# A change to a kernel

A Trainium2 kernel in Tile. Each change is traced through the code before it is run; then its result is given, and at the end why.

## The inputs

From the reference program:

~~~python
kernel_name = 'mk_cond_resid_d1_seqx_r2_f48a25'
_drawn_inputs = setup_inputs
def setup_inputs(seed: int=0):
    np.random.seed(seed)
    _w = jnp.asarray
    def _rec_inputs():
        import jax
        import jax.numpy as jnp
        _rk = jax.random.key(seed)
        x = -7.109e-05 + 0.9999 * jax.random.normal(jax.random.fold_in(_rk, 1), (128, 128, 512), jnp.float32)
        _lenS = 128 - jax.random.randint(jax.random.fold_in(_rk, 7), (128,), 0, max(1, 128 // 4) + 1, jnp.int32)
        _lenS2 = 128 - jax.random.randint(jax.random.fold_in(_rk, 8), (128,), 0, max(1, 128 // 4) + 1, jnp.int32)
        itok_B_0_8 = jax.random.randint(jax.random.fold_in(_rk, 11), (128,), 0, 9, jnp.int32)
        return (x, itok_B_0_8)
    x, itok_B_0_8 = _rec_inputs()
    def _L0_cond_setup():
        import jax, jax.numpy as jnp
        import numpy as np
        LN_EPS = 1e-05
        key = jax.random.key(seed)
        ks = jax.random.split(key, 8)
        B, S, H, A, L = (32, 1024, 512, 128, 10)
        return {'hidden_states': jax.random.normal(ks[0], (B, S, H), dtype=jnp.float32), 'language_ids': jax.random.randint(ks[1], (B,), 0, L, dtype=jnp.int64), 'W1': jax.random.normal(ks[2], (L, H, A), dtype=jnp.float32) * (1.0 / np.sqrt(H)), 'b1': jnp.zeros((L, A), dtype=jnp.float32), 'W2': jax.random.normal(ks[3], (L, A, H), dtype=jnp.float32) * (1.0 / np.sqrt(A)), 'b2': jnp.zeros((L, H), dtype=jnp.float32), 'gamma': jnp.ones((L, H), dtype=jnp.float32), 'beta': jnp.zeros((L, H), dtype=jnp.float32)}
    _L0_cond_all = _L0_cond_setup()
    _L0_cond_in = {k: v for k, v in _L0_cond_all.items() if k in ('W1', 'b1', 'W2', 'b2', 'gamma', 'beta')}
    del _L0_cond_all
    return {'x': x, 'itok_B_0_8': itok_B_0_8, 'L0_cond_W1': _L0_cond_in['W1'], 'L0_cond_b1': _L0_cond_in['b1'], 'L0_cond_W2': _L0_cond_in['W2'], 'L0_cond_b2': _L0_cond_in['b2'], 'L0_cond_gamma': _L0_cond_in['gamma'], 'L0_cond_beta': _L0_cond_in['beta']}
def setup_inputs(seed=0):
    import zlib
    import numpy as np
    out = dict(_drawn_inputs(seed))
    spreads = {'L0_cond_b1': (0.0, 0.1),
     'L0_cond_b2': (0.0, 0.1),
     'L0_cond_gamma': (1.0, 0.2),
     'L0_cond_beta': (0.0, 0.1)}
    factors = {}
    for name, (base, spread) in spreads.items():
        noise = np.random.default_rng([zlib.crc32(name.encode()), seed]).standard_normal(out[name].shape)
        drawn = base * np.exp(spread * noise) if base else spread * noise
        out[name] = jnp.asarray(drawn.astype(out[name].dtype))
    for name, factor in factors.items():
        out[name] = (out[name] * factor).astype(out[name].dtype)
    return out
~~~

## The kernel

This version passes the check below.

~~~python
from contextlib import ExitStack
import concourse.bass as bass
import concourse.tile as tile
from concourse import mybir
from concourse.masks import make_identity
from concourse._compat import with_exitstack
FP = mybir.dt.float32
BF = mybir.dt.bfloat16
I32 = mybir.dt.int32
AF = mybir.ActivationFunctionType
ALU = mybir.AluOpType
ET = mybir.EngineType
PSUM = bass.MemoryType.PSUM
P = 128
G = 4
EPS = 1e-5
BY_ID = 40
RING = 7
U = 2
@with_exitstack
def cond_resid_kernel(ctx: ExitStack, tc: tile.TileContext, x, itok, W1, b1, W2, b2, gamma, beta, out):
    nc = tc.nc
    B, S, H = x.shape
    L, _, A = W1.shape
    KC = H // P
    NG = B // G
    assert S == P and A == P and B % G == 0 and H % P == 0
    behind = mybir.DependencyInfo(mybir.DependencyClass.NoSync, mybir.DependencyReason.DATA)
    last = {}
    def keep(ins):
        engine = ins.ins.engine
        if engine in last:
            tc.add_manual_dep(ins.ins, last[engine], behind, reason="kept order")
        last[engine] = ins.ins.name
        return ins
    const = ctx.enter_context(tc.tile_pool(name="const", bufs=1))
    xp = ctx.enter_context(tc.tile_pool(name="xp", bufs=4))
    rp = ctx.enter_context(tc.tile_pool(name="rp", bufs=4))
    op = ctx.enter_context(tc.tile_pool(name="op", bufs=5))
    tp = ctx.enter_context(tc.tile_pool(name="tp", bufs=2))
    wp = ctx.enter_context(tc.tile_pool(name="wp", bufs=RING))
    st = ctx.enter_context(tc.tile_pool(name="st", bufs=6))
    p_x = ctx.enter_context(tc.tile_pool(name="p_x", bufs=1, space=PSUM))
    p_h = ctx.enter_context(tc.tile_pool(name="p_h", bufs=1, space=PSUM))
    p_s = ctx.enter_context(tc.tile_pool(name="p_s", bufs=1, space=PSUM))
    p_y = ctx.enter_context(tc.tile_pool(name="p_y", bufs=5, space=PSUM))
    xs = {}
    E = B - 5
    def load_x(g):
        t = xp.tile([P, G, H], FP, tag="x", name=f"x_{g}")
        keep(nc.sync.dma_start(out=t, in_=x[g * G : (g + 1) * G].rearrange("b s h -> s b h")))
        xs[g] = t
    def xb(b):
        return xs[b // G][:, b % G, :]
    rows = rp.tile([P, H], FP, tag="r", name="rows")
    b1r = const.tile([L, A], FP, name="b1r")
    w1 = const.tile([P, L, KC, A], FP, name="w1")
    w2 = const.tile([P, L * H], FP, name="w2")
    beta_b = const.tile([P, L * H], FP, name="beta_b")
    gamma_b = const.tile([P, L * H], FP, name="gamma_b")
    b2_b = const.tile([P, L * H], FP, name="b2_b")
    for g in range(3):
        xs[g] = xp.tile([P, G, H], FP, tag="x", name=f"x_{g}")
    def load_part(lo, hi):
        dst = xs[lo // G][:, lo % G : lo % G + hi - lo, :]
        keep(nc.sync.dma_start(out=dst, in_=x[lo:hi].rearrange("b s h -> s b h")))
    lang = const.tile([L, B + 1], I32, name="lang")
    keep(nc.sync.dma_start(out=lang[:, 0:B], in_=itok.rearrange("(o b) -> o b", o=1).to_broadcast([L, B])))
    keep(nc.scalar.dma_start(out=rows[0:L, :], in_=gamma))
    load_part(0, 1)
    keep(nc.scalar.dma_start(out=rows[L : 2 * L, :], in_=b2))
    load_part(1, 2)
    keep(nc.scalar.dma_start(out=b2_b[0:1, :], in_=b2.rearrange("(o l) h -> o (l h)", o=1)))
    load_part(2, 4)
    beta_rows = rp.tile([P, H], FP, tag="r", name="beta_rows")
    nc.gpsimd.memset(beta_rows, 0.0)
    for q in range(4):
        keep(nc.sync.dma_start(out=beta_rows[32 * q : 32 * q + L, :], in_=beta))
    keep(nc.scalar.dma_start(out=b1r, in_=b1))
    warm = const.tile([P, 1], FP, name="warm")
    keep(nc.vector.memset(warm, 1.0))
    keep(nc.scalar.activation(warm, warm, AF.Abs_reciprocal_sqrt))
    def load_w1(k):
        keep(
            nc.sync.dma_start(out=w1[:, :, k, :], in_=W1[:, k * P : (k + 1) * P, :].rearrange("l p a -> p l a"))
        )
    ones = const.tile([P, P], BF, name="ones")
    nc.gpsimd.memset(ones, 1.0)
    ident = const.tile([P, P], FP, name="ident")
    make_identity(nc, ident)
    weight = const.tile([L, B + 1], I32, name="weight")
    nc.gpsimd.iota(weight, [[-16, B + 1]], base=16 * B, channel_multiplier=-1)
    nc.gpsimd.iota(lang[:, B : B + 1], [[0, 1]], base=0, channel_multiplier=1)
    count = const.tile([L, L + 1], FP, name="count")
    nc.gpsimd.iota(count[:, 0:L], [[1, L]], base=0, channel_multiplier=0, allow_small_or_imprecise_dtypes=True)
    nc.gpsimd.iota(count[:, L : L + 1], [[0, 1]], base=0, channel_multiplier=1, allow_small_or_imprecise_dtypes=True)
    own = count[:, L : L + 1]
    eps = const.tile([P, 1], FP, name="eps")
    nc.gpsimd.memset(eps, EPS)
    R = 2 * L
    parts = const.tile([P, H], BF, name="parts")
    keep(nc.vector.memset(parts.bitcast(mybir.dt.uint32), 0))
    pick = const.tile([96, R], BF, name="pick")
    both = st.tile([P, R], FP, tag="both", name="both", bufs=1)[:96, :]
    keep(nc.vector.tensor_tensor(both, ident[:96, 0:R], ident[:96, 32 : 32 + R], ALU.add))
    keep(nc.vector.tensor_tensor(pick, both, ident[:96, 64 : 64 + R], ALU.add))
    keep(nc.vector.tensor_scalar(pick[:, 0:L], pick[:, 0:L], -0.5, None, ALU.mult))
    lids, w1s = {}, {}
    wrap = st.tile([L, B], I32, tag="wrap", name="wrap", bufs=1)
    keep(nc.vector.tensor_scalar(wrap, lang[:, 0:B], 0, L, ALU.is_lt, ALU.mult))
    keep(nc.vector.tensor_tensor(lang[:, 0:B], lang[:, 0:B], wrap, ALU.add))
    keep(nc.vector.tensor_scalar(lang[:, 0:B], lang[:, 0:B], 0, L - 1, ALU.max, ALU.min))
    seen = st.tile([L, B + 1], FP, tag="seen", name="seen", bufs=1)
    first = st.tile([L, 1], FP, tag="first", name="first", bufs=1)
    rank = st.tile([L, 1], FP, tag="rank", name="rank", bufs=1)
    above = st.tile([L, L], FP, tag="above", name="above", bufs=1)
    place = st.tile([L, L], FP, tag="place", name="place", bufs=1)
    own_of = st.tile([L, B], FP, tag="own", name="own_of", bufs=1)
    slots = const.tile([1, L + B], I32, name="slots")
    keep(nc.vector.scalar_tensor_tensor(seen, lang, own, weight, ALU.is_equal, ALU.mult))
    keep(nc.vector.tensor_reduce(first, seen, mybir.AxisListType.X, ALU.max))
    left = rp.tile([P, H], FP, tag="r", name="left")
    def rank_languages():
        order = p_s.tile([P, H], FP, tag="s", name="order")
        keep(nc.tensor.matmul(order[:L, 0:L], lhsT=first.to_broadcast([L, L]), rhs=ident[:L, :L], start=True, stop=True))
        keep(nc.vector.tensor_copy(parts[0:R, :], rows[0:R, :]))
        keep(nc.vector.tensor_scalar(above, order[:L, 0:L], first, None, ALU.is_gt, ALU.add, accum_out=rank))
        keep(nc.vector.tensor_scalar(own_of, lang[:, 0:B], own, None, ALU.is_equal))
        keep(nc.vector.tensor_scalar(place, count[:, 0:L], rank, None, ALU.is_equal))
        keep(nc.tensor.matmul(order[:1, L : 2 * L], lhsT=own, rhs=place, start=True, stop=True))
        keep(nc.tensor.matmul(order[:1, 2 * L : 2 * L + B], lhsT=rank, rhs=own_of, start=True, stop=True))
        keep(nc.vector.tensor_tensor(left[32 : 32 + R, :], rows[0:R, :], parts[0:R, :], ALU.subtract))
        keep(nc.vector.tensor_copy(slots, order[:1, L : 2 * L + B]))
    def rest_of_parts():
        keep(nc.vector.tensor_copy(parts[32 : 32 + R, :], left[32 : 32 + R, :]))
        keep(nc.vector.tensor_tensor(left[64 : 64 + R, :], left[32 : 32 + R, :], parts[32 : 32 + R, :], ALU.subtract))
        keep(nc.vector.tensor_copy(parts[64 : 64 + R, :], left[64 : 64 + R, :]))
    def values(src, engine, top):
        loads, vals = nc.values_load_multi_w_load_instructions(
            src,
            engines=[engine],
            min_val=0,
            max_val=top,
            skip_runtime_bounds_check_because="clamped, or counted, on the chip to 0..L-1 above",
        )
        for ins in loads:
            keep(ins)
        return vals
    def lid(b, engine):
        g = b // G
        if (g, engine) not in lids:
            lids[g, engine] = values(lang[0:1, g * G : (g + 1) * G], engine, L - 1)
        return lids[g, engine][b % G]
    def slot(b):
        if b < L:
            if ("slot", b) not in lids:
                lids["slot", b] = values(slots[0:1, L + b : L + b + 1], ET.PE, b)
            v = lids["slot", b]
            return v[0] if isinstance(v, (tuple, list)) else v
        g = b // G
        if ("slots", g) not in lids:
            lids["slots", g] = values(slots[0:1, L + g * G : L + (g + 1) * G], ET.PE, L - 1)
        return lids["slots", g][b % G]
    def load_by_id(b):
        w1s[b] = wp.tile([P, KC, A], FP, tag="w1s", name=f"w1s_{b}")
        src = W1[bass.ds(lid(b, ET.SP), 1)].rearrange("o (p k) a -> p (o k a)", k=KC)
        keep(nc.sync.dma_start(out=w1s[b].rearrange("p k a -> p (k a)"), in_=src))
    perm = []
    def load_slot(j):
        if j == 0:
            v = lid(0, ET.SP)
        else:
            if not perm:
                perm.extend(values(slots[0:1, 1:L], ET.SP, L - 1))
            v = perm[j - 1]
        src = W2[bass.ds(v, 1)].rearrange("o a h -> a (o h)")
        keep(nc.sync.dma_start(out=w2[:, j * H : (j + 1) * H], in_=src))
    load_by_id(0)
    load_slot(0)
    load_by_id(1)
    load_by_id(2)
    b1T = const.tile([P, L], FP, name="b1T")
    def transpose_b1():
        b1p = p_h.tile([P, P], FP, tag="h", name="b1p")
        keep(nc.tensor.transpose(b1p[:, :L], b1r, ident[:L, :L]))
        keep(nc.vector.tensor_copy(b1T, b1p[:, :L]))
    def spread_gamma(r):
        row = p_y.tile([P, H], FP, tag="y", name=f"row_{r}")
        pick_r = pick[:, r : r + 1].to_broadcast([96, P])
        keep(nc.tensor.matmul(row, lhsT=pick_r, rhs=parts[:96, :], start=True, stop=True))
        keep(nc.scalar.copy(gamma_b[:, r * H : (r + 1) * H], row))
    def spread_beta(lo, hi):
        for r in range(lo, hi):
            keep(nc.vector.stream_shuffle(beta_b[:, r * H : (r + 1) * H], beta_rows, [r] * 32))
    def spread_b2(lo, hi):
        cols = slice(lo * H, hi * H)
        keep(nc.gpsimd.partition_broadcast(b2_b[:, cols], b2_b[0:1, cols]))
    xT, hT, rs, os, ys, ssqs, nmeans, rstds = {}, {}, {}, {}, {}, {}, {}, {}
    phs, pxs, sums = {}, {}, {}
    def b2_by_matmul(b):
        return b < 4 or b == B - 1
    def b2_by_vector(b):
        return 8 <= b < B - 8 and (b % 4 == 1 if b < 24 else b % 16 in (1, 6, 11) or b % 32 == 30)
    def stage_w1(b):
        w1s[b] = wp.tile([P, KC, A], FP, tag="w1s", name=f"w1s_{b}")
        src = w1.rearrange("p l k a -> p (l k a)")[:, bass.ds(lid(b, ET.Activation) * (KC * A), KC * A)]
        keep(nc.scalar.copy(w1s[b].rearrange("p k a -> p (k a)"), src))
    def transpose_x(b):
        pxs[b] = p_x.tile([P, KC, P], FP, tag="xT", name=f"pxT_{b}")
        for k in range(KC):
            if b < BY_ID:
                cols = xb(b).rearrange("s (p k) -> s k p", k=KC)[:, k, :]
            else:
                cols = xb(b)[:, k * P : (k + 1) * P]
            keep(nc.tensor.transpose(pxs[b][:, k, :], cols, ident))
    def copy_xT(b):
        xT[b] = tp.tile([P, KC, P], FP, tag="xT", name=f"xT_{b}")
        keep(nc.scalar.copy(xT[b], pxs.pop(b)))
    def add_b2(b):
        if not b2_by_matmul(b) and not b2_by_vector(b):
            rs[b] = rp.tile([P, H], FP, tag="r", name=f"r_{b}")
            v = lid(b, ET.Pool)
            keep(nc.gpsimd.tensor_tensor(rs[b], xb(b), b2_b[:, bass.ds(v * H, H)], ALU.add))
    def add_beta(b):
        g, j = divmod(b, 2)
        if j == 0:
            os[g] = op.tile([P, 2, H], FP, tag="o", name=f"o_{g}")
        v = lid(b, ET.Pool)
        keep(nc.gpsimd.tensor_tensor(os[g][:, j, :], xb(b), beta_b[:, bass.ds(v * H, H)], ALU.add))
    def down(b):
        phs[b] = p_h.tile([P, P], FP, tag="h", name=f"ph_{b}")
        for k in range(KC):
            keep(
                nc.tensor.matmul(
                    phs[b], lhsT=w1s[b][:, k, :], rhs=xT[b][:, k, :], start=(k == 0), stop=(k == KC - 1)
                )
            )
        del xT[b], w1s[b]
    def relu(b):
        hT[b] = tp.tile([P, P], FP, tag="hT", name=f"hT_{b}", bufs=6)
        keep(nc.scalar.activation(hT[b], phs.pop(b), AF.Relu, bias=b1T[:, bass.ds(lid(b, ET.Activation), 1)]))
    def up(b):
        v = slot(b)
        ys[b] = p_y.tile([P, H], FP, tag="y", name=f"py_{b}")
        m = b2_by_matmul(b)
        if m:
            pick_b = pick[:, bass.ds(lid(b, ET.PE) + L, 1)].to_broadcast([96, P])
            keep(nc.tensor.matmul(ys[b], lhsT=pick_b, rhs=parts[:96, :], start=True, stop=False))
        keep(nc.tensor.matmul(ys[b], lhsT=hT[b], rhs=w2[:, bass.ds(v * H, H)], start=not m, stop=True))
        del hT[b]
    def col(tiles, b):
        return tiles[b // 2][:, b % 2 : b % 2 + 1]
    def vector_b2(b):
        if b2_by_vector(b):
            v = lid(b, ET.DVE)
            keep(nc.vector.tensor_tensor(ys[b], ys[b], b2_b[:, bass.ds(v * H, H)], ALU.add))
    def residual(b):
        r = rs.pop(b) if b in rs else xb(b)
        if b % 2 == 0:
            sums[b // 2] = st.tile([P, 2], FP, tag="sum", name=f"sum_{b // 2}")
        keep(
            nc.vector.scalar_tensor_tensor(ys[b], ys[b], 1.0, r, ALU.mult, ALU.add, accum_out=col(sums, b))
        )
    def negative_means(g):
        nmeans[g] = st.tile([P, 2], FP, tag="nmean", name=f"nmean_{g}")
        keep(
            nc.vector.scalar_tensor_tensor(
                nmeans[g], sums[g], -1.0 / H, ys[2 * g][:, 0:2], ALU.mult, ALU.bypass
            )
        )
    def scalar_means(g):
        nmeans[g] = st.tile([P, 2], FP, tag="nmean", name=f"nmean_{g}")
        keep(nc.scalar.activation(nmeans[g], sums[g], AF.Copy, scale=-1.0 / H))
    def square(b):
        g, j = divmod(b, 2)
        if j == 0:
            ssqs[g] = st.tile([P, 2], FP, tag="ssq", name=f"ssq_{g}")
        sq = tp.tile([P, H], FP, tag="sq", name=f"sq_{b}")
        keep(
            nc.scalar.activation(
                sq, ys[b], AF.Square, bias=col(sums, b), scale=-float(H), accum_out=col(ssqs, b)
            )
        )
    H3 = float(H) ** 3
    def root(ssq, t):
        keep(nc.scalar.activation(t, ssq, AF.Abs_reciprocal_sqrt, bias=eps, scale=1.0 / H3))
    def newton(n, ssq, t, u):
        if n == 1:
            keep(nc.vector.scalar_tensor_tensor(u, ssq, EPS * H3, t, ALU.add, ALU.mult))
        else:
            keep(nc.vector.scalar_tensor_tensor(u, u, 1.0 / H3, t, ALU.mult, ALU.mult))
    def newton_3(rstd, t, u):
        keep(nc.vector.scalar_tensor_tensor(rstd, u, -3.0, t, ALU.add, ALU.mult))
    parts_of = {}
    def of_pair(g):
        if g not in parts_of:
            parts_of[g] = p_s.tile([P, 2], FP, tag="s", name=f"root_{g}"), st.tile([P, 2], FP, tag="part", name=f"part_{g}")
        return parts_of[g]
    def deviation(g):
        root(ssqs[g], of_pair(g)[0])
    def rstd(g, n):
        t, u = of_pair(g)
        if n < 3:
            newton(n, ssqs[g], t, u)
        else:
            rstds[g] = st.tile([P, 2], FP, tag="rstd", name=f"rstd_{g}")
            newton_3(rstds[g], t, u)
            del ssqs[g], parts_of[g]
    def scale(b):
        v = lid(b, ET.DVE)
        keep(
            nc.vector.scalar_tensor_tensor(
                ys[b], ys[b], col(nmeans, b), gamma_b[:, bass.ds(v * H, H)], ALU.add, ALU.mult
            )
        )
    def finish(b):
        g, j = divmod(b, 2)
        o = os[g][:, j, :]
        keep(
            nc.vector.scalar_tensor_tensor(o, ys.pop(b), rstds[g][:, j : j + 1], o, ALU.mult, ALU.add)
        )
    def store(g):
        keep(nc.sync.dma_start(out=out[2 * g : 2 * g + 2].rearrange("b s h -> s b h"), in_=os.pop(g)))
        del rstds[g]
    def on(b):
        return 0 <= b < B
    shifts = {}
    def of_one(b):
        if -b not in parts_of:
            pool, tag = {E + 3: (p_h, "h"), E + 4: (p_x, "xT")}.get(b, (p_s, "s"))
            parts_of[-b] = pool.tile([P, 1], FP, tag=tag, name=f"root_of_{b}"), st.tile([P, 1], FP, tag="part", name=f"part_of_{b}")
        return parts_of[-b]
    def rstd_of(b, n):
        t, u = of_one(b)
        if n < 3:
            newton(n, ssqs[b], t, u)
        else:
            rstds[b] = st.tile([P, 1], FP, tag="rstd", name=f"rstd_{b}")
            newton_3(rstds[b], t, u)
    def deviation_of(b):
        ssqs[b] = st.tile([P, 1], FP, tag="ssq", name=f"ssq_{b}")
        sq = tp.tile([P, H], FP, tag="sq", name=f"sq_{b}")
        keep(nc.scalar.activation(sq, ys[b], AF.Square, bias=col(sums, b), scale=-float(H), accum_out=ssqs[b]))
        root(ssqs[b], of_one(b)[0])
    def rstd_col(b):
        return rstds[b] if b > E else rstds[b // 2][:, b % 2 : b % 2 + 1]
    def shift(b):
        shifts[b] = st.tile([P, 1], FP, tag="shift", name=f"shift_{b}")
        keep(nc.vector.tensor_scalar(shifts[b], col(nmeans, b), rstd_col(b), None, ALU.mult))
    def by_pool(b, scaled, cols=slice(0, H)):
        n = rp.tile([P, H], FP, tag="r", name=f"n_{b}")[:, cols]
        bias = 0.0 if scaled else shifts[b]
        keep(nc.scalar.activation(n, ys[b][:, cols], AF.Identity, bias=bias, scale=rstd_col(b)))
        if not scaled:
            keep(nc.gpsimd.tensor_tensor(n, n, gamma_b[:, bass.ds(lid(b, ET.Pool) * H, H)], ALU.mult))
        o = os[b // 2][:, b % 2, cols]
        keep(nc.gpsimd.tensor_tensor(o, n, o, ALU.add))
    def store_last(b, engine=nc.sync, cols=slice(0, H)):
        keep(engine.dma_start(out=out[b][:, cols], in_=os[b // 2][:, b % 2, cols]))
    def finish_cols(b, cols=slice(0, H)):
        o = os[b // 2][:, b % 2, cols]
        keep(nc.vector.scalar_tensor_tensor(o, ys[b][:, cols], rstd_col(b), o, ALU.mult, ALU.add))
    def tail(b):
        p = E // 2
        residual(b)
        if b == E + 1:
            rstd(p, 1)
            scale(E - 1)
            rstd(p, 2)
            finish(E - 2)
            store(p - 1)
            rstd(p, 3)
            deviation_of(b)
            shift(E)
            by_pool(E, False)
        elif b == E + 2:
            rstd_of(b - 1, 1)
            negative_means(b // 2)
            rstd_of(b - 1, 2)
            finish_cols(E - 1)
            store_last(E - 1)
            rstd_of(b - 1, 3)
            store_last(E)
            deviation_of(b)
        elif b == E + 3:
            left, right = slice(0, H // 2), slice(H // 2, H)
            few, most = slice(0, H // 4), slice(H // 4, H)
            shift(b - 2)
            by_pool(b - 2, False)
            residual(b + 1)
            rstd_of(b - 1, 1)
            scale(b - 1)
            negative_means(b // 2)
            rstd_of(b - 1, 2)
            deviation_of(b)
            scale(b)
            rstd_of(b - 1, 3)
            rstd_of(b, 1)
            deviation_of(b + 1)
            rstd_of(b, 2)
            finish_cols(b - 1, most)
            by_pool(b - 1, True, few)
            store_last(b - 2, nc.scalar)
            store_last(b - 1, nc.scalar)
            rstd_of(b, 3)
            rstd_of(b + 1, 1)
            finish_cols(b)
            store_last(b)
            rstd_of(b + 1, 2)
            scale(b + 1)
            rstd_of(b + 1, 3)
            for cols in (left, right):
                finish_cols(b + 1, cols)
                store_last(b + 1, nc.sync, cols)
    def spin(n, width):
        idle = p_s.tile([P, H], FP, tag="s", name="idle")
        for _ in range(n):
            keep(
                nc.tensor.matmul(
                    idle[:, :width], lhsT=ones, rhs=ones[:, 0:1].to_broadcast([P, width]), start=True, stop=True
                )
            )
    spin(7, H)
    rank_languages()
    def x_turn(b):
        transpose_x(b)
        copy_xT(b)
    def ahead(n):
        if n == 3:
            load_slot(1)
            load_part(4, 6)
        elif n == 5:
            load_part(6, 8)
        elif n == 7:
            load_part(8, 10)
        elif n == 9:
            load_part(10, 12)
        load_by_id(n)
        if 3 < n < L + 2:
            load_slot(n - 2)
    x_turn(0)
    transpose_b1()
    rest_of_parts()
    x_turn(1)
    spread_b2(0, L // 2)
    spread_b2(L // 2, L)
    spread_gamma(0)
    spread_gamma(1)
    spread_beta(0, 2)
    spread_beta(2, 4)
    down(0)
    relu(0)
    spread_gamma(2)
    spread_gamma(3)
    spread_beta(4, 6)
    x_turn(2)
    for n in range(3, RING + 1):
        ahead(n)
    up(0)
    down(1)
    relu(1)
    spread_gamma(4)
    spread_gamma(5)
    spread_beta(6, 8)
    spread_beta(8, 10)
    for i in range(3, B + U):
        b = i - U - 1
        if b > G and b % G == 2 and b // G + 3 < NG:
            load_x(b // G + 3)
        if i == 6:
            load_x(3)
        if i in (16, 21, 26, 31):
            load_w1((i - 16) // 5)
        if on(i):
            transpose_x(i)
        if b <= E:
            add_b2(b + 2)
            add_beta(b)
        if on(i - 1):
            down(i - 1)
        if i + RING - 2 < BY_ID:
            ahead(i + RING - 2)
        if i < 5:
            for r in (2 * i, 2 * i + 1):
                spread_gamma(r)
        if on(i):
            copy_xT(i)
        if b == 2:
            scalar_means(0)
            deviation(0)
        if on(i - 1):
            relu(i - 1)
        if BY_ID <= i + 1 and on(i + 1):
            stage_w1(i + 1)
        if on(i - U):
            up(i - U)
        g, half = divmod(b, 2)
        p = g - 1
        mine, old = 0 <= p < B // 2, 0 <= p - 1 < B // 2
        if b == E:
            add_b2(b + 3)
            add_beta(b + 1)
            add_b2(b + 4)
            for n in range(b + 2, B):
                add_beta(n)
        if b > E:
            tail(b)
        elif half == 0:
            if on(b):
                vector_b2(b)
                residual(b)
                square(b)
            if mine:
                scale(2 * p)
                rstd(p, 1)
            if old:
                finish(2 * p - 1)
                store(p - 1)
        else:
            if on(b):
                vector_b2(b)
            if mine:
                rstd(p, 2)
            if on(b):
                residual(b)
                square(b)
            if mine:
                rstd(p, 3)
                scale(2 * p + 1)
            if mine:
                finish(2 * p)
        if 0 < g and b <= E and half == 1:
            scalar_means(g)
            deviation(g)
        for n, engine in ((i + 3, ET.Activation), (b + 1, ET.DVE), (b + 5, ET.Pool)):
            if on(n):
                lid(n, engine)
        if on(i - U + 3):
            slot(i - U + 3)
_INS = [
    "x",
    "itok_B_0_8",
    "L0_cond_W1",
    "L0_cond_b1",
    "L0_cond_W2",
    "L0_cond_b2",
    "L0_cond_gamma",
    "L0_cond_beta",
]
_OUTS = [((128, 128, 512), "float32")]
def kernel(**inputs):
    import numpy as _np
    import concourse.bacc as _bacc
    import concourse.tile as _tile
    from concourse import mybir as _mybir
    from concourse.bass_utils import run_bass_kernel_spmd as _run
    nc = _bacc.Bacc("TRN2", target_bir_lowering=False, num_devices=1)
    arrays, args = {}, []
    for name in _INS:
        a = _np.ascontiguousarray(inputs[name])
        arrays[f"in_{name}_dram"] = a
        args.append(nc.dram_tensor(f"in_{name}_dram", a.shape, _mybir.dt.from_np(a.dtype), kind="ExternalInput").ap())
    for i, (shape, dtype) in enumerate(_OUTS):
        dt = _mybir.dt.from_np(_np.dtype(dtype))
        args.append(nc.dram_tensor(f"out_{i}_dram", shape, dt, kind="ExternalOutput").ap())
    with _tile.TileContext(nc) as tc:
        cond_resid_kernel(tc, *args)
    r = _run(nc, [arrays], core_ids=[0])
    got = tuple(r.results[0][f"out_{i}_dram"] for i in range(len(_OUTS)))
    return got[0]
~~~

## The check

Each version is built for the chip and then run in the instruction-level simulator with its race detector on. The run must end, and the outputs must be finite and agree with the reference within bounds. A version can fail by a data race, a semaphore race, a deadlock, NaN or inf, wrong values, a read of memory that it has not written, or a refusal by the build. The simulator fills memory that was never written with NaN and refuses most reads of bytes that still belong to an earlier tile. Tile gives a tile its slot at its first write; tiles of one tag take their slots in the order in which the code first writes them, while other ready work may be reordered; a deadlock over slots is found when the kernel is built. The race detector takes semaphore waits and drains, with what follows from them, as order. Queue order serves between TensorE's matmuls and transposes, except in the row-tile case below; on another engine it does not order a compute instruction's write after an earlier compute instruction's read, whatever the distance. It also counts as data races, when nothing orders them, two engines on one PSUM bank and 32-partition quadrant, reads included; two matmuls from different row tiles of one tiling mode into one bank and quadrant; and two Pool instructions in which different Q7 cores both read or both write the same 16 partitions, the cores being counted from each operand's start partition. A wait on an engine's compute instruction covers its earlier compute instructions. Most reads of SBUF or PSUM bytes last written under another tensor's name are refused, padding included.

## Change 1, to the kernel above

~~~diff
--- before.py
+++ after.py
@@ -66,16 +66,13 @@
         keep(nc.sync.dma_start(out=dst, in_=x[lo:hi].rearrange("b s h -> s b h")))
     lang = const.tile([L, B + 1], I32, name="lang")
     keep(nc.sync.dma_start(out=lang[:, 0:B], in_=itok.rearrange("(o b) -> o b", o=1).to_broadcast([L, B])))
-    keep(nc.scalar.dma_start(out=rows[0:L, :], in_=gamma))
+    keep(nc.scalar.dma_start(out=rows[0:L, :], in_=beta))
     load_part(0, 1)
-    keep(nc.scalar.dma_start(out=rows[L : 2 * L, :], in_=b2))
+    keep(nc.scalar.dma_start(out=rows[L : 2 * L, :], in_=gamma))
     load_part(1, 2)
+    keep(nc.scalar.dma_start(out=rows[2 * L : 3 * L, :], in_=b2))
+    load_part(2, 4)
     keep(nc.scalar.dma_start(out=b2_b[0:1, :], in_=b2.rearrange("(o l) h -> o (l h)", o=1)))
-    load_part(2, 4)
-    beta_rows = rp.tile([P, H], FP, tag="r", name="beta_rows")
-    nc.gpsimd.memset(beta_rows, 0.0)
-    for q in range(4):
-        keep(nc.sync.dma_start(out=beta_rows[32 * q : 32 * q + L, :], in_=beta))
     keep(nc.scalar.dma_start(out=b1r, in_=b1))
     warm = const.tile([P, 1], FP, name="warm")
     keep(nc.vector.memset(warm, 1.0))
@@ -97,14 +94,14 @@
     own = count[:, L : L + 1]
     eps = const.tile([P, 1], FP, name="eps")
     nc.gpsimd.memset(eps, EPS)
-    R = 2 * L
+    R = 3 * L
     parts = const.tile([P, H], BF, name="parts")
     keep(nc.vector.memset(parts.bitcast(mybir.dt.uint32), 0))
     pick = const.tile([96, R], BF, name="pick")
     both = st.tile([P, R], FP, tag="both", name="both", bufs=1)[:96, :]
     keep(nc.vector.tensor_tensor(both, ident[:96, 0:R], ident[:96, 32 : 32 + R], ALU.add))
     keep(nc.vector.tensor_tensor(pick, both, ident[:96, 64 : 64 + R], ALU.add))
-    keep(nc.vector.tensor_scalar(pick[:, 0:L], pick[:, 0:L], -0.5, None, ALU.mult))
+    keep(nc.vector.tensor_scalar(pick[:, L : 2 * L], pick[:, L : 2 * L], -0.5, None, ALU.mult))
     lids, w1s = {}, {}
     wrap = st.tile([L, B], I32, tag="wrap", name="wrap", bufs=1)
     keep(nc.vector.tensor_scalar(wrap, lang[:, 0:B], 0, L, ALU.is_lt, ALU.mult))
@@ -119,22 +116,23 @@
     slots = const.tile([1, L + B], I32, name="slots")
     keep(nc.vector.scalar_tensor_tensor(seen, lang, own, weight, ALU.is_equal, ALU.mult))
     keep(nc.vector.tensor_reduce(first, seen, mybir.AxisListType.X, ALU.max))
-    left = rp.tile([P, H], FP, tag="r", name="left")
+    def upper(t, lo):
+        return t[lo : lo + R, :].bitcast(BF)[:, 1 : 2 * H : 2]
     def rank_languages():
         order = p_s.tile([P, H], FP, tag="s", name="order")
         keep(nc.tensor.matmul(order[:L, 0:L], lhsT=first.to_broadcast([L, L]), rhs=ident[:L, :L], start=True, stop=True))
-        keep(nc.vector.tensor_copy(parts[0:R, :], rows[0:R, :]))
+        keep(nc.vector.tensor_tensor(rows[32 : 32 + R, :], rows[0:R, :], upper(rows, 0), ALU.subtract))
         keep(nc.vector.tensor_scalar(above, order[:L, 0:L], first, None, ALU.is_gt, ALU.add, accum_out=rank))
         keep(nc.vector.tensor_scalar(own_of, lang[:, 0:B], own, None, ALU.is_equal))
         keep(nc.vector.tensor_scalar(place, count[:, 0:L], rank, None, ALU.is_equal))
+        keep(nc.vector.tensor_tensor(parts[64 : 64 + R, :], rows[32 : 32 + R, :], upper(rows, 32), ALU.subtract))
+        keep(nc.scalar.copy(parts[0:R, :], upper(rows, 0)))
+        keep(nc.scalar.copy(parts[32 : 32 + R, :], upper(rows, 32)))
+        return order
+    def place_languages(order):
         keep(nc.tensor.matmul(order[:1, L : 2 * L], lhsT=own, rhs=place, start=True, stop=True))
         keep(nc.tensor.matmul(order[:1, 2 * L : 2 * L + B], lhsT=rank, rhs=own_of, start=True, stop=True))
-        keep(nc.vector.tensor_tensor(left[32 : 32 + R, :], rows[0:R, :], parts[0:R, :], ALU.subtract))
         keep(nc.vector.tensor_copy(slots, order[:1, L : 2 * L + B]))
-    def rest_of_parts():
-        keep(nc.vector.tensor_copy(parts[32 : 32 + R, :], left[32 : 32 + R, :]))
-        keep(nc.vector.tensor_tensor(left[64 : 64 + R, :], left[32 : 32 + R, :], parts[32 : 32 + R, :], ALU.subtract))
-        keep(nc.vector.tensor_copy(parts[64 : 64 + R, :], left[64 : 64 + R, :]))
     def values(src, engine, top):
         loads, vals = nc.values_load_multi_w_load_instructions(
             src,
@@ -184,14 +182,20 @@
         b1p = p_h.tile([P, P], FP, tag="h", name="b1p")
         keep(nc.tensor.transpose(b1p[:, :L], b1r, ident[:L, :L]))
         keep(nc.vector.tensor_copy(b1T, b1p[:, :L]))
-    def spread_gamma(r):
+    def spread(r, copier):
+        t = (beta_b, gamma_b)[r // L]
         row = p_y.tile([P, H], FP, tag="y", name=f"row_{r}")
         pick_r = pick[:, r : r + 1].to_broadcast([96, P])
         keep(nc.tensor.matmul(row, lhsT=pick_r, rhs=parts[:96, :], start=True, stop=True))
-        keep(nc.scalar.copy(gamma_b[:, r * H : (r + 1) * H], row))
-    def spread_beta(lo, hi):
-        for r in range(lo, hi):
-            keep(nc.vector.stream_shuffle(beta_b[:, r * H : (r + 1) * H], beta_rows, [r] * 32))
+        dst = t[:, r % L * H : (r % L + 1) * H]
+        if copier is nc.scalar:
+            keep(nc.scalar.copy(dst, row))
+        else:
+            keep(nc.vector.tensor_copy(dst, row))
+    turn = list(range(2 * L))
+    def spread_turn(lo, hi):
+        for n in range(lo, hi):
+            spread(turn[n], nc.scalar if n % 2 else nc.vector)
     def spread_b2(lo, hi):
         cols = slice(lo * H, hi * H)
         keep(nc.gpsimd.partition_broadcast(b2_b[:, cols], b2_b[0:1, cols]))
@@ -244,7 +248,7 @@
         ys[b] = p_y.tile([P, H], FP, tag="y", name=f"py_{b}")
         m = b2_by_matmul(b)
         if m:
-            pick_b = pick[:, bass.ds(lid(b, ET.PE) + L, 1)].to_broadcast([96, P])
+            pick_b = pick[:, bass.ds(lid(b, ET.PE) + 2 * L, 1)].to_broadcast([96, P])
             keep(nc.tensor.matmul(ys[b], lhsT=pick_b, rhs=parts[:96, :], start=True, stop=False))
         keep(nc.tensor.matmul(ys[b], lhsT=hT[b], rhs=w2[:, bass.ds(v * H, H)], start=not m, stop=True))
         del hT[b]
@@ -420,8 +424,8 @@
                     idle[:, :width], lhsT=ones, rhs=ones[:, 0:1].to_broadcast([P, width]), start=True, stop=True
                 )
             )
-    spin(7, H)
-    rank_languages()
+    spin(6, H)
+    order = rank_languages()
     def x_turn(b):
         transpose_x(b)
         copy_xT(b)
@@ -438,31 +442,23 @@
         load_by_id(n)
         if 3 < n < L + 2:
             load_slot(n - 2)
+    spread_b2(0, L // 2)
+    spread_b2(L // 2, L)
     x_turn(0)
     transpose_b1()
-    rest_of_parts()
+    place_languages(order)
     x_turn(1)
-    spread_b2(0, L // 2)
-    spread_b2(L // 2, L)
-    spread_gamma(0)
-    spread_gamma(1)
-    spread_beta(0, 2)
-    spread_beta(2, 4)
+    spread_turn(0, 4)
     down(0)
     relu(0)
-    spread_gamma(2)
-    spread_gamma(3)
-    spread_beta(4, 6)
+    spread_turn(4, 8)
     x_turn(2)
     for n in range(3, RING + 1):
         ahead(n)
-    up(0)
     down(1)
     relu(1)
-    spread_gamma(4)
-    spread_gamma(5)
-    spread_beta(6, 8)
-    spread_beta(8, 10)
+    spread_turn(8, 11)
+    up(0)
     for i in range(3, B + U):
         b = i - U - 1
         if b > G and b % G == 2 and b // G + 3 < NG:
@@ -480,9 +476,8 @@
             down(i - 1)
         if i + RING - 2 < BY_ID:
             ahead(i + RING - 2)
-        if i < 5:
-            for r in (2 * i, 2 * i + 1):
-                spread_gamma(r)
+        if i < 6:
+            spread_turn(3 * i + 2, 3 * i + 5)
         if on(i):
             copy_xT(i)
         if b == 2:
~~~

### Trace

1. The diff in order.
 - DMA hunk: `rows` (tag "r", pool `rp`) receives beta in 0:10, gamma in 10:20 and b2 in 20:30; the `b2_b[0:1]` load moves behind `load_part(2, 4)`; `beta_rows`, its memset and its four DMAs go.
 - `R` goes from 20 to 30, which resizes `pick` and `both`; the -0.5 moves to columns 10:20.
 - `left` and `rest_of_parts` go; `upper` views fp32 rows as bf16 with step 2; two ScalarE copies and a VectorE subtraction fill `parts`.
 - `rank_languages` is split, so `order` (pool `p_s`, one bank) lives longer.
 - `spread` replaces `spread_gamma` and `spread_beta`, through tag "y" (5 banks), copied by ScalarE or VectorE.
 - `up`: the pick offset becomes `2 * L`.
 - `spin(7, H)` becomes `spin(6, H)`; both `spread_b2` calls and `up(0)` move; the loop spreads three rows a trip while `i < 6`.

2. Who writes `rows` before it is read? `rows[0:R, :]` is 0:30, covered by three DMAs of 10 rows. The VectorE subtraction writes `rows[32:62]`, the same name, before `upper(rows, 32)` is read. Rows 30, 31 and 62 up are never read. The removed `beta_rows` has no remaining reader, and `left` in `tail` is a local slice. No unwritten byte is read.

3. Is `upper` the right view? `t[lo : lo + R, :].bitcast(BF)` has 1024 bf16 elements; `1 : 2 * H : 2` selects 1, 3, ..., 1023, which is 512 elements, matching H. Element 1 of each pair is the upper half of the little-endian fp32 word. It starts 2 bytes in, and the Trainium skill's SBUF page lets a bf16 operand start at any multiple of 2 bytes. Shape and alignment fit.

4. Do the three parts add up to the value? A fp32 value has 24 significant bits; the truncated upper half keeps 8. `rows[32:62]` is the exact remainder of at most 16 bits; its upper half keeps at least 8, leaving at most 8, which the bf16 write to `parts[64:94]` holds exactly. ScalarE writes `parts[0:30]` and `parts[32:62]` as bf16 from bf16. The sum is as good as fp32.

5. Operand legality. First subtraction: both inputs start at partition 0, output at 32, 30 partitions. Second: both inputs start at 32, output in `parts` at 64. Both inputs of each start in one quadrant, so neither is the two-quadrant form that the Trainium skill's VectorE page ties to a hang. Output at a different quadrant also occurs within the bounds of 32 partitions.

6. Does `pick` select correctly? `ident[:96, 0:30]`, `[32:62]` and `[64:94]` put ones at partitions r, 32+r, 64+r of column r. For r = 29 these are 29, 61, 93, the last b2 row and its parts. `parts` rows 30, 31, 62, 63, 94, 95 hold zeros from the whole-tile memset, so the 96-row contraction reads no NaN.

7. Is the -0.5 on the right rows? `newton_3` gives (u - 3)·t, a factor of -2 that gamma must cancel. Columns 10:20 are gamma, beta (0:10) and b2 (20:30) stay at one. In `up`, `lid + 2 * L` runs 20..29, inside 30 columns. Values agree with the reference.

8. Are all rows spread, in time? `turn` is 0..19. Before the loop: 0-3, 4-7, 8-10. At i=3: `3 * i + 2` = 11 to 13; i=4: 14 to 16; i=5: 17 to 19. All 20 are done once. `t` takes r // 10, with offset r % 10. The first `add_beta(0)` stands at i=3, after rows 0..9 were written. The first `scale` needs `mine`, p = 0, so b = 2, i = 5; its `scale(0)` stands after `spread_turn(17, 20)`. A runtime offset over all of `gamma_b` therefore has every writer ahead of it in the code, and Tile adds the waits.

9. Can tag "y" run out? First writes: rows 0..10, y0, rows 11-13, y1, 14-16, y2, 17-19, y3, y4, y5. At i=5, y0, y1, y2 are live, leaving two banks. Row 19 needs row 17's or row 18's bank; row 17's is freed by a ScalarE copy that queues behind `square(1)`. That needs `residual(1)`, whose VectorE predecessors and `up(1)` all lie earlier on their queues. y3 then takes a freed bank, y4 at i=6 fills five live tiles, and y5 at i=7 waits for `finish(0)` issued at i=6. No cycle in a middle or later trip; after i=5 the sequence carries only y tiles.

10. Does the longer life of `order` block anything? `p_s` has one slot. Between `rank_languages` and `place_languages` the code writes `p_x`, then `p_h`, and no "s" tile. The next "s" tile is `root_0` at b=2. The TensorE order is first ranking matmul, transposes of x 0, b1 transpose, placement matmuls. VectorE order puts `b1T` before `slots`, which follows that. Of the loads, the x 0 transposes need only `load_part(0, 1)`, issued before any SP load that waits on `slots`. No circular wait.

11. Bank sharing and accumulation. The placement matmuls clear the bits of the `order` bank, but nothing accumulates there, and data stays. `above` has been read by then: `place` depends on `rank`, its accumulator output. Row tiles that are live at the same time lie in separate banks, so their ScalarE and VectorE copies touch different banks.

12. Moves of `up(0)` and `spread_b2`. `up(0)` reads slot 0 of `w2`, loaded early; `hT` has 6 slots. `down(1)` needs `w1s_1` and `xT_1`, both earlier; `ahead(7)` reuses the ring slot that `down(0)` freed. `spread_b2` still follows the `b2_b[0:1]` load in the code and precedes its first use, `add_b2(4)`; its two Pool instructions are unchanged in form, with disjoint columns. The intervening Pool setup has no new overlapping operand.

13. Space and pools. `rp` still has 4 slots of 2 KiB, with `rows` taking one until the part copies are done. `pick` and `both` grow by tens of bytes, so no sum is needed.

14. Weighing: values, coverage, slots and waits all close. The riskiest new access is the step-2 bf16 view of `rows`, closed by `1 : 2 * H : 2` giving exactly 512 upper halves; the bank pressure at i=5 closes by the copies freeing rows before y3. The forecast is a pass.

Verdict before the run: it passes the check (chance of passing: 88 in 100).

### Result

The version passed the check. It also gave the right result on a Trainium2 chip.

## Why change 1 passed

A near version read memory that it had not written, or went out of bounds:

~~~text
RuntimeError: Attempt to read data for sbuf tensor beta_b_92 (id: 10) accessed memory that's uninitialized
~~~

From that version to this one:

~~~diff
--- before.py
+++ after.py
@@ -193,5 +193,5 @@
         else:
             keep(nc.vector.tensor_copy(dst, row))
-    turn = [r // 2 + (L if r % 2 == 0 else 0) for r in range(2 * L)]
+    turn = list(range(2 * L))
     def spread_turn(lo, hi):
         for n in range(lo, hi):
~~~

The order of the row spreads could most easily have broken the change. `add_beta(0)` at i=3 reads `beta_b` at a runtime offset, so any of its ten rows may be wanted. Before the loop `spread_turn(0, 4)`, `spread_turn(4, 8)` and `spread_turn(8, 11)` write `turn[0]` to `turn[10]`. With `turn = list(range(2 * L))` these are beta rows 0 to 9 and gamma row 0. The other nine gamma rows follow at i=3, 4 and 5, and the first `scale(0)` stands after `spread_turn(17, 20)` in trip i=5.

The near version differs only in `turn`. Its list starts 10, 0, 11, 1, so the first eleven entries hold six gamma rows and beta rows 0 to 4. Beta rows 5 to 9 are written later in the code than `add_beta(0)`, where no dependency on an earlier write can cover them. The message names `beta_b` as uninitialized. It does not name the read; `add_beta(0)` is the likely one, because it is the first read of `beta_b`. The deciding rule is the check's: memory that was never written must as a rule not be read.

The trace in hindsight. The forecast was right. Step 8 decided it: it counts the rows of each `spread_turn` call and sets all ten beta rows before `add_beta(0)` and all gamma rows before `scale(0)`. Step 11 is false in its words "`above` has been read by then": `above` is written and nothing reads it; what has been read is `order[:L, 0:L]`, and `rank` comes from that same instruction. Its conclusion stands. Step 14 calls the bf16 view the riskiest access, while the near version failed on the coverage that step 8 closed. The pass settles the doubts on tag "y" in step 9 and on the life of `order` in step 10.

To carry over. When a table read at a runtime offset is filled row by row between other stages, list which rows each fill call writes under the new order, and check that every row that a read may want is written before that read in the code.
